# A change to a kernel

A Trainium2 kernel in Tile for eight cores. Each change is traced through the code before it is run; then its result is given, and at the end why.

## The inputs

From the reference program:

~~~python
kernel_name = 'mk_xattn_ffn_d1_seqx_r4_d55149'
~~~

The reference program's inputs, by name, type and shape, before any split over the cores:

~~~text
x: bfloat16 [16, 128, 512]
ctx_1024: bfloat16 [16, 128, 256]
fside_BxSx2_0: bfloat16 [16, 128, 2]
L0_xattn_Wq: bfloat16 [512, 512]
L0_xattn_Wkv: bfloat16 [256, 1024]
L0_xattn_Wout: bfloat16 [512, 512]
L0_xattn_bout: bfloat16 [512]
L0_ffn_gate_w: bfloat16 [16, 512]
L0_ffn_bias: bfloat16 [16]
L0_ffn_shared_w1: bfloat16 [352, 512]
L0_ffn_shared_w3: bfloat16 [352, 512]
L0_ffn_shared_w2: bfloat16 [512, 352]
L0_ffn_w1: bfloat16 [16, 352, 512]
L0_ffn_w3: bfloat16 [16, 352, 512]
L0_ffn_w2: bfloat16 [16, 512, 352]
~~~

## The kernel

This version passes the check below.

~~~python
import math
import numpy as np
from concourse import bass, mybir
BF = mybir.dt.bfloat16
F32 = mybir.dt.float32
I32 = mybir.dt.int32
U32 = mybir.dt.uint32
ALU = mybir.AluOpType
ACT = mybir.ActivationFunctionType
AX = mybir.AxisListType
E_ = mybir.EngineType
NCORE = 8
H = 512
I = 352
E = 16
NB = 2
NH = 32
SLOTS = 6
ITILES = [(0, 128), (128, 128), (256, 96)]
def input_shard_spec():
    ax = ("core_a", "core_b", "hbm")
    return {
        "x": (ax, None, None),
        "ctx_1024": (ax, None, None),
        "fside_BxSx2_0": (ax, None, None),
    }
def _consts():
    k = np.zeros((128, 52), np.float32)
    f = 10000.0 ** (-np.arange(4) / 4.0)
    freq = np.zeros((2, 4, 2), np.float32)
    freq[0] = f[:, None]
    freq[1, :, 0] = -f
    freq[1, :, 1] = f
    k[:, 0:16] = freq.reshape(-1)
    k[:, 16:24] = math.pi / 2
    p = np.arange(128)
    k[:, 33] = (p // 16) % 2
    k[:, 32] = 1 - k[:, 33]
    k[:, 34] = p
    k[:, 35:37] = -0.5
    k[:, 37:52] = np.arange(15)
    return k
def kernel(tc, ins, outs):
    nc = tc.nc
    out = outs[0]
    groups = [list(range(NCORE))]
    NU = SLOTS + 1
    NP = SLOTS // 2
    with (
        tc.sbuf_pool(name="const", bufs=1) as cp,
        tc.sbuf_pool(name="work", bufs=2) as wp,
        tc.sbuf_pool(name="wts", bufs=1) as rp,
        tc.psum_pool(name="pbig", bufs=2) as pbig,
        tc.psum_pool(name="pav", bufs=3) as pav,
        tc.psum_pool(name="pt", bufs=2) as pt,
        tc.psum_pool(name="pw", bufs=1) as pw,
    ):
        bias_bc = cp.tile([128, E], BF, name="bias_bc")
        nc.sync.dma_start(out=bias_bc[:], in_=ins["L0_ffn_bias"][:].unsqueeze(0).broadcast_to([128, E]))
        pos = cp.tile([128, NB, 2], BF, name="pos")
        nc.scalar.dma_start(out=pos[:], in_=ins["fside_BxSx2_0"].rearrange("b p d -> p b d"))
        x_sb = cp.tile([128, NB, H], BF, name="x_sb")
        nc.sync.dma_start(out=x_sb[:], in_=ins["x"].rearrange("b p f -> p b f"))
        kc = cp.tile([128, 52], F32, name="kc")
        nc.gpsimd.dma_start(out=kc[:], in_=nc.inline_tensor(_consts(), name="kconsts")[:, :])
        mask_e, mask_o, iopf, mhalf = (kc[:, 32:33], kc[:, 33:34], kc[:, 34:35], kc[:, 35:37])
        c_sb = cp.tile([128, NB, 256], BF, name="c_sb")
        nc.scalar.dma_start(out=c_sb[:], in_=ins["ctx_1024"].rearrange("b p f -> p b f"))
        wkv = cp.tile([128, 2, 1024], BF, name="wkv")
        nc.sync.dma_start(out=wkv[:], in_=ins["L0_xattn_Wkv"].rearrange("(t p) n -> p t n", p=128))
        wq = cp.tile([128, 4, H], BF, name="wq")
        nc.scalar.dma_start(out=wq[:], in_=ins["L0_xattn_Wq"].rearrange("(t p) n -> p t n", p=128))
        pid = nc.sync.partition_id()
        zz = cp.tile([128, 512], BF, name="zz")
        nc.vector.memset(zz[:], 0.0)
        ident = cp.tile([128, 128], BF, name="ident")
        nc.gpsimd.memset(ident[:], 0.0)
        nc.gpsimd.affine_select(
            out=ident[:], in_=ident[:], pattern=[[-1, 128]], compare_op=ALU.not_equal, fill=1.0, base=0, channel_multiplier=1
        )
        ones = cp.tile([1, 128], BF, name="ones")
        nc.gpsimd.memset(ones[:], 1.0)
        iot = cp.tile([128, E], F32, name="iot")
        nc.gpsimd.iota(iot[:], pattern=[[1, E]], base=0, channel_multiplier=0, allow_small_or_imprecise_dtypes=True)
        wbank = pw.tile([128, 512], F32, name="wbank")
        def warm(n):
            for _ in range(n):
                w = pbig.tile([128, 512], F32, tag="big", name="warm")
                nc.tensor.matmul(w[:], zz[:, 0:128], zz[:], start=True, stop=True)
        def fil(n):
            for _ in range(n):
                nc.tensor.matmul(wbank[:, 0:256], zz[:, 0:128], zz[:, 0:256], start=True, stop=True)
        warm(10)
        with tc.manual_schedule(engines={E_.PE, E_.DVE, E_.Activation, E_.Pool}):
            bias_f = cp.tile([128, E], F32, name="bias_f")
            nc.vector.tensor_copy(bias_f[:], bias_bc[:])
            sbias = cp.tile([128, E], F32, name="sbias")
            sidx = cp.tile([128, E], U32, name="sidx")
            bias_r = cp.tile([128, E], F32, name="bias_r")
            nc.vector.max(sbias[:, 0:8], bias_f[:])
            nc.vector.max_index(sidx[:, 0:8], sbias[:, 0:8], bias_f[:])
            pos_f = cp.tile([128, NB, 2], F32, name="pos_f")
            nc.vector.tensor_copy(pos_f[:], pos[:])
            srec = rp.tile([128, NCORE, I + 192], BF, name="srec")
            prec = [rp.tile([128, NCORE, 2 * I + 384], BF, name=f"prec{q}") for q in range(NP)]
            def w13_ap(u, j, kt, o, n):
                if u == 0:
                    return srec[:, j * 4 + kt, o : o + n]
                q, hf = divmod(u - 1, 2)
                return prec[q][:, hf * 4 + kt, j * I + o : j * I + o + n]
            def w2_ap(u, it, n, h0, hn):
                if u == 0:
                    return srec[0:n, h0 // 64 : (h0 + hn) // 64, I + it * 64 : I + (it + 1) * 64]
                q, hf = divmod(u - 1, 2)
                o = 2 * I + it * 128
                return prec[q][0:n, hf * 4 + h0 // 128 : hf * 4 + (h0 + hn) // 128, o : o + 128]
            kcol = nc.sync.snap((pid % 4) * 128)
            half = nc.sync.snap(pid // 4)
            sn13 = rp.tile([88, 2, 4, 128], BF, name="sn13")
            sn2 = rp.tile([64, I], BF, name="sn2")
            for j, n in enumerate(("L0_ffn_shared_w1", "L0_ffn_shared_w3")):
                nc.sync.dma_start(out=sn13[:, j], in_=ins[n][:, bass.ds(kcol, 128)].rearrange("(j p) h -> p j h", p=88))
            nc.sync.dma_start(out=sn2[:], in_=ins["L0_ffn_shared_w2"][bass.ds(pid * 64, 64), :])
            pn = []
            for q in range(NP):
                e = nc.values_load(
                    sidx[0:1, bass.ds(half + 2 * q, 1)],
                    engines=[mybir.EngineType.SP],
                    min_val=0,
                    max_val=E - 1,
                    skip_runtime_bounds_check_because="index of a value within 16 biases",
                )
                n13 = rp.tile([88, 2, 4, 128], BF, name=f"pn13_{q}")
                n2 = rp.tile([128, I], BF, name=f"pn2_{q}")
                for j, n in enumerate(("L0_ffn_w1", "L0_ffn_w3")):
                    nc.sync.dma_start(
                        out=n13[:, j],
                        in_=ins[n][bass.ds(e, 1), :, bass.ds(kcol, 128)].rearrange("a (j p) h -> p (a j) h", p=88),
                    )
                nc.sync.dma_start(out=n2[:], in_=ins["L0_ffn_w2"][bass.ds(e, 1), bass.ds(kcol, 128), :].rearrange("a h i -> (a h) i"))
                pn.append((n13, n2))
            wout = cp.tile([128, 4, H], BF, name="wout")
            nc.sync.dma_start(out=wout[:], in_=ins["L0_xattn_Wout"].rearrange("(t p) n -> p t n", p=128))
            ssend = rp.tile([128, I + 192], BF, name="ssend")
            psend = [rp.tile([128, 2 * I + 384], BF, name=f"psend{q}") for q in range(NP)]
            nc.gpsimd.memset(ssend[96:128, I + 128 : I + 192], 0.0)
            for t in psend:
                nc.gpsimd.memset(t[96:128, 2 * I + 256 : 2 * I + 384], 0.0)
            pidp = nc.tensor.partition_id()
            hoff = nc.tensor.snap((pidp // 4) * 512)
            ang = cp.tile([128, NB, 2, 2, 4, 2], F32, name="ang")
            for d in range(2):
                nc.vector.tensor_mul(
                    ang[:, :, :, d].rearrange("p b t f c -> p b t (f c)"),
                    kc[:, 0:16].rearrange("p (t f) -> p t f", t=2).unsqueeze(1).broadcast_to([128, NB, 2, 8]),
                    pos_f[:, :, d : d + 1].unsqueeze(3).broadcast_to([128, NB, 2, 8]),
                )
            angf = ang[:].rearrange("p b t d f c -> p (b t d f c)")
            cosv = ang[:, :, 0].rearrange("p b d f c -> p b (d f c)")
            nc.vector.tensor_scalar(cosv, cosv, math.pi / 2, None, ALU.add)
            kf = cp.tile([128, 64], F32, name="kf")
            ki = cp.tile([128, 64], I32, name="ki")
            nc.vector.tensor_scalar(kf[:], angf, 1.0 / (2 * math.pi), None, ALU.mult)
            nc.vector.tensor_copy(ki[:], kf[:])
            nc.vector.tensor_copy(kf[:], ki[:])
            red = cp.tile([128, 64], F32, name="red")
            nc.vector.scalar_tensor_tensor(red[:], kf[:], -2 * math.pi, angf, ALU.mult, ALU.add)
            nc.vector.tensor_scalar(red[:], red[:], math.pi, -math.pi, ALU.min, ALU.max)
            tab = cp.tile([128, NB, 2, 16], BF, name="tab")
            nc.scalar.activation(tab[:].rearrange("p b t f -> p (b t f)"), red[:], ACT.Sin)
            nc.scalar.preload_act_table_set("exp_and_others")
            gate = cp.tile([E, H], BF, name="gate")
            nc.scalar.dma_start(out=gate[:], in_=ins["L0_ffn_gate_w"][:, :])
            bout = cp.tile([1, H], BF, name="bout")
            nc.scalar.dma_start(out=bout[:], in_=ins["L0_xattn_bout"][:].unsqueeze(0))
            perm = cp.tile([E, E], BF, name="perm")
            mva = [cp.tile([128, 2], F32, name=f"mva{b}") for b in range(NB)]
            rsa = [cp.tile([128, 1], F32, name=f"rsa{b}") for b in range(NB)]
            def ln1_stats(b):
                st = wp.tile([128, 6], F32, tag="lnst", name="st")
                nc.vector.bn_stats(st[:], x_sb[:, b])
                nc.vector.bn_aggr(mva[b][:], st[:])
                nc.vector.tensor_scalar(rsa[b][:], mva[b][:, 1:2], 1e-5, None, ALU.add)
                nc.gpsimd.tensor_tensor(rsa[b][:], rsa[b][:], mhalf[:, 0:1], ALU.pow)
            def sort_tail():
                nc.vector.match_replace(bias_r[:], sbias[:, 0:8], bias_f[:], -3.0e38)
                nc.vector.max(sbias[:, 8:16], bias_r[:])
                nc.vector.max_index(sidx[:, 8:16], sbias[:, 8:16], bias_r[:])
                sidx_f = cp.tile([128, E], F32, name="sidx_f")
                nc.vector.tensor_copy(sidx_f[:], sidx[:])
                nc.vector.tensor_scalar(perm[:], sidx_f[0:E, :], iopf[0:E, :], None, ALU.is_equal)
            vaug = [cp.tile([128, NH, 17], BF, name=f"v{b}") for b in range(NB)]
            def pool_setup():
                for b in range(NB):
                    nc.gpsimd.memset(vaug[b][:, :, 16], 1.0)
                nc.gpsimd.tensor_copy(selm[:], ident[0:E, 0:E].unsqueeze(2).broadcast_to([E, E, 128]))
            selm = cp.tile([E, E, 128], BF, name="selm")
            cT = [cp.tile([128, 2, 128], BF, name=f"cT{b}") for b in range(NB)]
            xT = [cp.tile([128, 4, 128], BF, name=f"xT{b}") for b in range(NB)]
            raw = {n: cp.tile([128, H], BF, name=f"raw{n}") for n in ("k0", "q0", "k1", "q1")}
            qT = [cp.tile([128, 4, 128], BF, name=f"qt{b}") for b in range(NB)]
            kE = [cp.tile([128, 4, 128], BF, name=f"ke{b}") for b in range(NB)]
            kO = [cp.tile([128, 4, 128], BF, name=f"ko{b}") for b in range(NB)]
            gT = cp.tile([128, 4, E], BF, name="gT")
            x1 = [cp.tile([128, H], F32, name=f"x1_{b}") for b in range(NB)]
            hT = cp.tile([128, 4, NB, 128], BF, name="hT")
            combT = cp.tile([E, NB, 128], BF, name="combT")
            attn = [cp.tile([128, H], BF, name=f"attn{b}") for b in range(NB)]
            def tslot():
                return pt.tile([128, 512], BF, tag="t", name="pt")[:]
            cps, xps = {}, {}
            def c_pe(b):
                cps[b] = tslot()[:, 0:256].rearrange("p (t c) -> p t c", t=2)
                for t in range(2):
                    nc.tensor.transpose(cps[b][:, t, :], c_sb[:, b, t * 128 : (t + 1) * 128], ident[:])
            def c_dve(b):
                nc.vector.tensor_copy(cT[b][:], cps[b])
            def proj_k(b):
                pk = pav.tile([128, H], F32, tag="a", name=f"pk{b}")
                for t in range(2):
                    nc.tensor.matmul(pk[:], cT[b][:, t, :], wkv[:, t, 0:512], start=(t == 0), stop=(t == 1))
                nc.scalar.copy(raw[f"k{b}"][:], pk[:])
            def xn_dve(b):
                xps[b] = wp.tile([128, H], BF, tag="xn", name=f"xn{b}")
                nc.vector.tensor_scalar(xps[b][:], x_sb[:, b], mva[b][:, 0:1], rsa[b][:], ALU.subtract, ALU.mult)
            def x_pe(b):
                xn = xps[b]
                xps[b] = tslot().rearrange("p (t c) -> p t c", t=4)
                for t in range(4):
                    nc.tensor.transpose(xps[b][:, t, :], xn[:, t * 128 : (t + 1) * 128], ident[:])
            def x_dve(b):
                nc.vector.tensor_copy(xT[b][:], xps[b])
            def proj_q(b):
                pq = pav.tile([128, H], F32, tag="a", name=f"pq{b}")
                for t in range(4):
                    nc.tensor.matmul(pq[:], xT[b][:, t, :], wq[:, t, :], start=(t == 0), stop=(t == 3))
                nc.scalar.copy(raw[f"q{b}"][:], pq[:])
            def front_v(b):
                pv = pav.tile([128, H], F32, tag="a", name=f"pv{b}")
                for t in range(2):
                    nc.tensor.matmul(pv[:], cT[b][:, t, :], wkv[:, t, 512:1024], start=(t == 0), stop=(t == 1))
                nc.scalar.copy(vaug[b][:, :, 0:16], pv[:].rearrange("p (h d) -> p h d", d=16))
            rots, pTs = {}, {}
            def rope_dve(nm, b, mid=None):
                r = raw[nm]
                m1 = wp.tile([128, H], BF, tag="m1", name=f"m1{nm}")
                m2 = wp.tile([128, NH, 8, 2], BF, tag="m2", name=f"m2{nm}")
                nc.vector.tensor_mul(
                    m1[:].rearrange("p (a c) -> p a c", c=16),
                    r[:].rearrange("p (a c) -> p a c", c=16),
                    tab[:, b, 0].unsqueeze(1).broadcast_to([128, NH, 16]),
                )
                rw = r[:].rearrange("p (a f c) -> p a f c", f=8, c=2)
                ts = tab[:, b, 1].rearrange("p (f c) -> p f c", c=2)
                for c in range(2):
                    nc.vector.tensor_mul(m2[:, :, :, c], rw[:, :, :, 1 - c], ts[:, :, c].unsqueeze(1).broadcast_to([128, NH, 8]))
                if mid:
                    mid()
                rots[nm] = rot = wp.tile([128, H], BF, tag="rot", name=f"rot{nm}")
                nc.vector.tensor_add(rot[:], m1[:], m2[:].rearrange("p a b c -> p (a b c)"))
            def rope_pe(nm):
                pTs[nm] = pT = tslot().rearrange("p (t c) -> p t c", t=4)
                for c in range(4):
                    nc.tensor.transpose(pT[:, c, :], rots[nm][:, c * 128 : (c + 1) * 128], ident[:])
            def k_even(b):
                nc.scalar.mul(kE[b][:], pTs[f"k{b}"], mask_e)
            def k_odd(b):
                nc.vector.tensor_scalar(kO[b][:], pTs[f"k{b}"], mask_o, None, ALU.mult)
            def q_done(b):
                nc.vector.tensor_copy(qT[b][:], pTs[f"q{b}"])
            def gates():
                pg = tslot().bitcast(F32)[:, 0:64].rearrange("p (t c) -> p t c", t=4)
                for c in range(4):
                    nc.tensor.matmul(pg[:, c, :], gate[:, c * 128 : (c + 1) * 128], perm[:], start=True, stop=True)
                nc.vector.tensor_copy(gT[:], pg)
            def send_shared(cc):
                wbf = pt.tile([128, 544], BF, tag="t", name="p13s")
                p13 = wbf[:, 0:352].rearrange("p (a b) -> p a b", a=4)
                flat = sn13[:].rearrange("p a j h -> p (a j h)")
                for j in range(4):
                    nc.tensor.transpose(p13[:, j, :], flat[:, bass.ds(hoff + j * 128, 128)], ident[0:88, 0:88])
                p2 = wbf[:, 352:544].rearrange("p (a b) -> p a b", a=3)
                for j, (o, n) in enumerate(ITILES):
                    nc.tensor.transpose(p2[0:n, j, :], sn2[:, o : o + n], ident[0:64, 0:64])
                nc.scalar.copy(ssend[:, 0 : I + 128], wbf[:, 0 : I + 128])
                nc.scalar.copy(ssend[0:96, I + 128 : I + 192], p2[0:96, 2, :])
                inc = cc.remote_dma_broadcast_einops(srec[:], ssend[:], remote_sem=cc.sems[0], repeat="R p f -> S p R f")
                cc.wait_inc(cc.sems[0], inc, acquire=[srec[:]])
            p2s, p13s = {}, {}
            def pair_pe(q):
                n13, n2 = pn[q]
                p13s[q] = pt.tile([128, 704], BF, tag="t", name="p13")
                p13 = p13s[q][:].rearrange("p (a b c) -> p a b c", a=2, b=4)
                for a in range(2):
                    for j in range(4):
                        nc.tensor.transpose(p13[:, a, j, :], n13[:, a, j, :], ident[0:88, 0:88])
                p2s[q] = p2 = tslot()[:, 0:384].rearrange("p (a b) -> p a b", a=3)
                for j, (o, n) in enumerate(ITILES):
                    nc.tensor.transpose(p2[0:n, j, :], n2[:, o : o + n], ident[:])
            def pair_send(cc, q, cp13, cp2):
                d, p2 = psend[q], p2s[q]
                cp13(d[:, 0 : 2 * I], p13s[q][:])
                cp2(d[:, 2 * I : 2 * I + 256], p2[:, 0:2, :].rearrange("p a b -> p (a b)"))
                cp2(d[0:96, 2 * I + 256 : 2 * I + 384], p2[0:96, 2, :])
                inc = cc.remote_dma_broadcast_einops(prec[q][:], d[:], remote_sem=cc.sems[q + 1], repeat="R p f -> S p R f")
                cc.wait_inc(cc.sems[q + 1], inc, acquire=[prec[q][:]])
            exs, avs, pos_ = {}, {}, {}
            def logits(i):
                b, cpair, g = i // 8, i // 4 % 2, i % 4
                lg = pbig.tile([128, 2, 2, 128], F32, tag="big", name="lg")
                for c2 in range(2):
                    c = cpair * 2 + c2
                    for par, kk in ((0, kE[b]), (1, kO[b])):
                        nc.tensor.matmul(
                            lg[:, c2, par, :],
                            kk[32 * g : 32 * g + 32, c, :],
                            qT[b][32 * g : 32 * g + 32, c, :],
                            start=True,
                            stop=True,
                            tile_position=(32 * g, 0),
                        )
                exs[i] = wp.tile([128, 2, 2, 128], BF, tag="ex", name="ex", bufs=6)
                nc.scalar.activation(exs[i][:], lg[:], ACT.Exp, scale=0.25)
            def values(i):
                b, cpair, g = i // 8, i // 4 % 2, i % 4
                if g == 0:
                    avs[i // 4] = pav.tile([128, 16, 17], F32, tag="a", name=f"av{i // 4}")
                av = avs[i // 4]
                for c2 in range(2):
                    for par in range(2):
                        hl = c2 * 8 + g * 2 + par
                        nc.tensor.matmul(
                            av[:, hl, :], exs[i][:, c2, par, :], vaug[b][:, cpair * 16 + hl, :], start=True, stop=True
                        )
            def norm(b, cpair):
                av = avs[b * 2 + cpair]
                if True:
                    rec = wp.tile([128, 16], F32, tag="rec", name="rec")
                    nc.vector.reciprocal(rec[:], av[:, :, 16])
                    nc.vector.tensor_mul(
                        attn[b][:, cpair * 256 : (cpair + 1) * 256].rearrange("p (h d) -> p h d", d=16),
                        av[:, :, 0:16],
                        rec[:].unsqueeze(2).broadcast_to([128, 16, 16]),
                    )
            def out_pre(b):
                po = pav.tile([128, H], F32, tag="a", name=f"po{b}")
                nc.tensor.matmul(po[:], ones[:], bout[:], start=True, stop=False)
                nc.tensor.matmul(po[:], ident[:], x_sb[:, b], start=False, stop=False)
                pos_[b] = po
            def out_half(b, h):
                po = pos_[b]
                pa = tslot()[:, 0:256].rearrange("p (t c) -> p t c", t=2)
                for c in range(2):
                    nc.tensor.transpose(pa[:, c, :], attn[b][:, (h * 2 + c) * 128 : (h * 2 + c + 1) * 128], ident[:])
                aT = wp.tile([128, 2, 128], BF, tag="aT", name="aT")
                nc.vector.tensor_copy(aT[:], pa)
                for c in range(2):
                    nc.tensor.matmul(po[:], aT[:, c, :], wout[:, h * 2 + c, :], start=False, stop=(h == 1 and c == 1))
            def ln2(b):
                po = pos_[b]
                st = wp.tile([128, 6], F32, tag="lnst", name="st")
                mv = wp.tile([128, 2], F32, tag="lnmv", name="mv")
                th = wp.tile([128, 1], F32, tag="lnth", name="th")
                tv = wp.tile([128, 1], F32, tag="lntv", name="tv")
                ti = wp.tile([128, 1], I32, tag="lnti", name="ti")
                rs = wp.tile([128, 1], F32, tag="lnrs", name="rs")
                nc.vector.bn_stats(st[:], po[:])
                nc.vector.bn_aggr(mv[:], st[:])
                nc.vector.tensor_scalar(tv[:], mv[:, 1:2], 1e-5, None, ALU.add)
                nc.vector.tensor_scalar(ti[:], tv[:].bitcast(I32), 1, None, ALU.logical_shift_right)
                nc.vector.tensor_scalar(rs[:].bitcast(I32), ti[:], -1.0, float(0x5F3759DF), ALU.mult, ALU.add)
                nc.vector.tensor_scalar(th[:], tv[:], -0.5, None, ALU.mult)
                for _ in range(3):
                    nc.vector.scalar_tensor_tensor(tv[:], rs[:], rs[:], th[:], ALU.mult, ALU.mult)
                    nc.vector.scalar_tensor_tensor(rs[:], tv[:], 1.5, rs[:], ALU.add, ALU.mult)
                hn = wp.tile([128, H], BF, tag="hn", name="hn")
                nc.vector.tensor_scalar(hn[:], po[:], mv[:, 0:1], rs[:], ALU.subtract, ALU.mult)
                nc.scalar.copy(x1[b][:], po[:])
                hns[b] = hn
            hns = {}
            def h_out(b):
                hn = hns[b]
                ph = tslot().rearrange("p (t c) -> p t c", t=4)
                for c in range(4):
                    nc.tensor.transpose(ph[:, c, :], hn[:, c * 128 : (c + 1) * 128], ident[:])
                nc.vector.tensor_copy(hT[:, :, b, :], ph)
            def route(b):
                pl = tslot().bitcast(F32)[:, 0:E]
                for c in range(4):
                    nc.tensor.matmul(pl, hT[:, c, b, :], gT[:, c, :], start=(c == 0), stop=(c == 3))
                sc = wp.tile([128, E], F32, tag="sc", name="sc")
                nc.scalar.activation(sc[:], pl, ACT.Tanh, scale=0.5)
                nc.vector.tensor_scalar(sc[:], sc[:], 0.5, 0.5, ALU.mult, ALU.add)
                rt = wp.tile([128, E], F32, tag="rt", name="rt")
                nc.vector.tensor_add(rt[:], sc[:], sbias[:])
                m8 = wp.tile([128, 8], F32, tag="m8", name="m8")
                i8 = wp.tile([128, 8], U32, tag="i8", name="i8")
                f8 = wp.tile([128, 2], F32, tag="f8", name="f8")
                nc.vector.max(m8[:], rt[:])
                nc.vector.max_index(i8[:], m8[:], rt[:])
                nc.vector.tensor_copy(f8[:], i8[:, 0:2])
                mk = wp.tile([128, E], F32, tag="mk", name="mk")
                nc.vector.tensor_scalar(mk[:], iot[:], f8[:, 0:1], None, ALU.is_equal)
                nc.vector.scalar_tensor_tensor(mk[:], iot[:], f8[:, 1:2], mk[:], ALU.is_equal, ALU.add)
                sel = wp.tile([128, E], F32, tag="sel", name="sel")
                ssum = wp.tile([128, 1], F32, tag="ssum", name="ssum")
                nc.vector.tensor_mul(sel[:], sc[:], mk[:])
                nc.vector.reduce_sum(ssum[:], sel[:], axis=AX.X)
                cb = wp.tile([128, E], BF, tag="cb", name="cb")
                nc.vector.reciprocal(ssum[:], ssum[:])
                nc.vector.tensor_scalar(cb[:], sel[:], ssum[:], None, ALU.mult)
                pcb = tslot()[0:E, 0:128]
                nc.tensor.transpose(pcb, cb[:], ident[:])
                nc.vector.tensor_copy(combT[:, b, :], pcb)
            hTf = hT[:].rearrange("p c b t -> p c (b t)")
            combf = combT[:].rearrange("p b t -> p (b t)")
            hh = [cp.tile([128, 3, NB, 128], BF, name=f"hh{u}") for u in range(NU)]
            turn = [0]
            def up(u, b0, nb, between=None, defer=False):
                late = []
                n_tok = nb * 128
                tok = slice(b0 * 128, b0 * 128 + n_tok)
                if u > 0:
                    pcw = pt.tile([128, 256], F32, tag="t", name="pcw")[:, 0:n_tok]
                    nc.tensor.matmul(pcw, selm[:, u - 1, :], combf[:, tok], start=True, stop=True)
                    cw = wp.tile([128, n_tok], BF, tag="cw", name="cw")
                    nc.scalar.copy(cw[:], pcw)
                for it, (o, n) in enumerate(ITILES):
                    if between and it in between:
                        between[it]()
                    turn[0] ^= 1
                    if turn[0]:
                        pab = pbig.tile([128, 2, n_tok], F32, tag="big", name="pab")
                    else:
                        pab = pav.tile([128, 2, n_tok], F32, tag="a", name="pab")
                    for j in range(2):
                        for kt in range(4):
                            nc.tensor.matmul(
                                pab[0:n, j, :], w13_ap(u, j, kt, o, n), hTf[:, kt, tok], start=(kt == 0), stop=(kt == 3)
                            )
                    s = wp.tile([128, n_tok], BF, tag="s", name="s", bufs=4)
                    nc.scalar.activation(s[0:n], pab[0:n, 0, :], ACT.Silu)
                    def mults(s=s, n=n, it=it, pab=pab):
                        if u > 0:
                            nc.vector.tensor_mul(s[0:n], s[0:n], cw[0:n])
                        nc.vector.tensor_mul(
                            hh[u][0:n, it, b0 : b0 + nb, :].rearrange("p b t -> p (b t)"), s[0:n], pab[0:n, 1, :]
                        )
                    late.append(mults)
                    if not defer:
                        late.pop()()
                return late
            act, dve = nc.scalar.copy, nc.vector.tensor_copy
            def run(fs):
                for f in fs:
                    f()
            def step(i, nf=1):
                values(i)
                if i + 2 < 16:
                    logits(i + 2)
                fil(nf)
            with tc.collective(
                replica_groups=groups, shared_outs=[srec[:]] + [t[:] for t in prec], sems=NP + 1
            ) as cc:
                ln1_stats(0)
                c_pe(0)
                c_dve(0)
                c_pe(1)
                fil(8)
                ln1_stats(1)
                c_dve(1)
                pool_setup()
                proj_k(0)
                fil(4)
                xn_dve(0)
                x_pe(0)
                proj_k(1)
                fil(6)
                rope_dve("k0", 0, lambda: x_dve(0))
                proj_q(0)
                fil(4)
                rope_pe("k0")
                xn_dve(1)
                k_even(0)
                front_v(0)
                x_pe(1)
                rope_dve("q0", 0, lambda: k_odd(0))
                x_dve(1)
                send_shared(cc)
                fil(4)
                rope_pe("q0")
                q_done(0)
                logits(0)
                logits(1)
                proj_q(1)
                rope_dve("k1", 1)
                step(0)
                rope_pe("k1")
                k_even(1)
                k_odd(1)
                step(1)
                pair_pe(0)
                pair_send(cc, 0, dve, dve)
                rope_dve("q1", 1)
                front_v(1)
                step(2)
                rope_pe("q1")
                q_done(1)
                step(3)
                norm(0, 0)
                step(4)
                sort_tail()
                step(5)
                gates()
                out_pre(0)
                step(6)
                out_half(0, 0)
                step(7)
                norm(0, 1)
                step(8)
                out_half(0, 1)
                pair_pe(1)
                pair_send(cc, 1, dve, dve)
                step(9)
                ln2(0)
                step(10)
                step(11)
                norm(1, 0)
                h_out(0)
                step(12)
                pair_pe(2)
                pair_send(cc, 2, dve, dve)
                step(13)
                nc.scalar.preload_act_table(ACT.Silu)
                out_pre(1)
                route(0)
                step(14)
                out_half(1, 0)
                step(15)
                norm(1, 1)
                late = up(0, 0, 1, defer=True)
                out_half(1, 1)
                run(late)
                ln2(1)
                up(1, 0, 1)
                h_out(1)
                up(0, 1, 1)
                route(1)
                up(1, 1, 1)
            for u in range(2, NU - 2):
                up(u, 0, 2)
            HC = H // 2
            osb = [cp.tile([128, HC], BF, name=f"osb{i}") for i in range(2 * NB)]
            every = [cp.tile([128, NCORE, HC], BF, name=f"every{i}") for i in range(2 * NB)]
            outv = out.rearrange("(r b) p (c f) -> b c p r f", r=NCORE, b=NB, c=2)
            with tc.collective(replica_groups=groups, shared_outs=[t[:] for t in every], sems=2 * NB) as cc:
                for b in range(NB):
                    for u in range(NU - 2, NU):
                        up(u, b, 1)
                    for c in range(2):
                        i = b * 2 + c
                        y = pav.tile([128, HC], F32, tag="a", name=f"y{i}")
                        for u in range(NU):
                            for it, (o, n) in enumerate(ITILES):
                                nc.tensor.matmul(
                                    y[:],
                                    hh[u][0:n, it, b, :],
                                    w2_ap(u, it, n, c * HC, HC),
                                    start=(u == 0 and it == 0),
                                    stop=(u == NU - 1 and it == 2),
                                )
                        nc.vector.tensor_add(osb[i][:], y[:], x1[b][:, c * HC : (c + 1) * HC])
                        inc = cc.remote_dma_broadcast_einops(every[i][:], osb[i][:], remote_sem=cc.sems[i], repeat="R p f -> S p R f")
                        cc.wait_inc(cc.sems[i], inc, acquire=[every[i][:]])
            for b in range(NB):
                for c in range(2):
                    nc.sync.dma_start(out=outv[b, c], in_=every[b * 2 + c][:])
~~~

## The check

Each version is built for the chip and then run in the instruction-level simulator with its race detector on. The run must end, and the outputs must be finite and agree with the reference within bounds. A version can fail by a data race, a semaphore race, a deadlock, NaN or inf, wrong values, a read of memory that it has not written, or a refusal by the build. The simulator fills memory that was never written with NaN and refuses most reads of bytes that still belong to an earlier tile. Tile gives a tile its slot at its first write; tiles of one tag take their slots in the order in which the code first writes them, while other ready work may be reordered; a deadlock over slots is found when the kernel is built. The race detector takes semaphore waits and drains, with what follows from them, as order. Queue order serves between TensorE's matmuls and transposes, except in the row-tile case below; on another engine it does not order a compute instruction's write after an earlier compute instruction's read, whatever the distance. It also counts as data races, when nothing orders them, two engines on one PSUM bank and 32-partition quadrant, reads included; two matmuls from different row tiles of one tiling mode into one bank and quadrant; and two Pool instructions in which different Q7 cores both read or both write the same 16 partitions, the cores being counted from each operand's start partition. A wait on an engine's compute instruction covers its earlier compute instructions. Most reads of SBUF or PSUM bytes last written under another tensor's name are refused, padding included.

## Change 1, to the kernel above

~~~diff
--- before.py
+++ after.py
@@ -264,6 +264,10 @@
                     nc.tensor.transpose(pT[:, c, :], rots[nm][:, c * 128 : (c + 1) * 128], ident[:])
             def k_even(b):
                 nc.scalar.mul(kE[b][:], pTs[f"k{b}"], mask_e)
+            def k_odd_act(b):
+                nc.scalar.mul(kO[b][:], pTs[f"k{b}"], mask_o)
+            def k_even_dve(b):
+                nc.vector.tensor_scalar(kE[b][:], pTs[f"k{b}"], mask_e, None, ALU.mult)
             def k_odd(b):
                 nc.vector.tensor_scalar(kO[b][:], pTs[f"k{b}"], mask_o, None, ALU.mult)
             def q_done(b):
@@ -273,8 +277,9 @@
                 for c in range(4):
                     nc.tensor.matmul(pg[:, c, :], gate[:, c * 128 : (c + 1) * 128], perm[:], start=True, stop=True)
                 nc.vector.tensor_copy(gT[:], pg)
-            def send_shared(cc):
-                wbf = pt.tile([128, 544], BF, tag="t", name="p13s")
+            shp = {}
+            def shared_pe():
+                shp[0] = wbf = pt.tile([128, 544], BF, tag="t", name="p13s")
                 p13 = wbf[:, 0:352].rearrange("p (a b) -> p a b", a=4)
                 flat = sn13[:].rearrange("p a j h -> p (a j h)")
                 for j in range(4):
@@ -282,8 +287,10 @@
                 p2 = wbf[:, 352:544].rearrange("p (a b) -> p a b", a=3)
                 for j, (o, n) in enumerate(ITILES):
                     nc.tensor.transpose(p2[0:n, j, :], sn2[:, o : o + n], ident[0:64, 0:64])
+            def shared_send(cc):
+                wbf = shp[0]
                 nc.scalar.copy(ssend[:, 0 : I + 128], wbf[:, 0 : I + 128])
-                nc.scalar.copy(ssend[0:96, I + 128 : I + 192], p2[0:96, 2, :])
+                nc.scalar.copy(ssend[0:96, I + 128 : I + 192], wbf[0:96, I + 128 : I + 192])
                 inc = cc.remote_dma_broadcast_einops(srec[:], ssend[:], remote_sem=cc.sems[0], repeat="R p f -> S p R f")
                 cc.wait_inc(cc.sems[0], inc, acquire=[srec[:]])
             p2s, p13s = {}, {}
@@ -466,70 +473,74 @@
                 c_pe(0)
                 c_dve(0)
                 c_pe(1)
-                fil(8)
+                fil(2)
                 ln1_stats(1)
                 c_dve(1)
                 pool_setup()
                 proj_k(0)
-                fil(4)
+                fil(3)
                 xn_dve(0)
                 x_pe(0)
                 proj_k(1)
-                fil(6)
-                rope_dve("k0", 0, lambda: x_dve(0))
+                fil(2)
+                x_dve(0)
+                rope_dve("k0", 0)
                 proj_q(0)
-                fil(4)
                 rope_pe("k0")
                 xn_dve(1)
                 k_even(0)
+                k_odd_act(0)
+                rope_dve("q0", 0)
+                fil(2)
+                shared_pe()
                 front_v(0)
-                x_pe(1)
-                rope_dve("q0", 0, lambda: k_odd(0))
-                x_dve(1)
-                send_shared(cc)
-                fil(4)
+                fil(8)
+                shared_send(cc)
                 rope_pe("q0")
                 q_done(0)
+                x_pe(1)
+                x_dve(1)
+                fil(2)
                 logits(0)
                 logits(1)
                 proj_q(1)
                 rope_dve("k1", 1)
                 step(0)
+                pair_pe(0)
                 rope_pe("k1")
-                k_even(1)
+                step(1)
+                k_even_dve(1)
                 k_odd(1)
-                step(1)
-                pair_pe(0)
                 pair_send(cc, 0, dve, dve)
                 rope_dve("q1", 1)
+                step(2)
                 front_v(1)
-                step(2)
+                step(3)
                 rope_pe("q1")
                 q_done(1)
-                step(3)
                 norm(0, 0)
                 step(4)
                 sort_tail()
                 step(5)
+                out_pre(0)
+                pair_pe(1)
+                pair_send(cc, 1, dve, dve)
+                step(6)
                 gates()
-                out_pre(0)
-                step(6)
-                out_half(0, 0)
                 step(7)
                 norm(0, 1)
+                out_half(0, 0)
                 step(8)
+                step(9)
                 out_half(0, 1)
-                pair_pe(1)
-                pair_send(cc, 1, dve, dve)
-                step(9)
+                step(10)
                 ln2(0)
-                step(10)
                 step(11)
                 norm(1, 0)
-                h_out(0)
-                step(12)
                 pair_pe(2)
                 pair_send(cc, 2, dve, dve)
+                step(12)
+                h_out(0)
                 step(13)
                 nc.scalar.preload_act_table(ACT.Silu)
                 out_pre(1)
~~~

### Trace

1. The hunks, in order.
 - `k_odd_act(b)` and `k_even_dve(b)` are new: the odd mask of K on ScalarE into `kO[b]`, the even mask on VectorE into `kE[b]`. Both read the `pTs["k.."]` tile (PSUM tag "t").
 - `send_shared` becomes `shared_pe` (7 transposes into a "t" tile kept in `shp[0]`) and `shared_send` (two ScalarE copies into `ssend`, then the broadcast on `cc.sems[0]`). The second copy now addresses `wbf[0:96, 480:544]`.
 - Main sequence: smaller `fil` counts; `x_dve(0)` moves before `rope_dve("k0", 0)`; `k_odd_act(0)` replaces the `mid` call; `shared_pe`, `shared_send`, `x_pe(1)` and `x_dve(1)` move.
 - `pair_pe(0)` moves before `rope_pe("k1")`, while `pair_send(cc, 0, dve, dve)` stays after `k_even_dve(1)` and `k_odd(1)`.
 - `front_v(1)`, `rope_pe("q1")`, `q_done(1)`, `pair_pe(1)` with its send, `gates`, `out_half(0, *)`, `ln2(0)`, `pair_pe(2)` with its send and `h_out(0)` shift among the steps.

2. New operands. `k_odd_act` is `nc.scalar.mul(kO[b][:], pTs[...], mask_o)`: a PSUM bf16 read, an SBUF bf16 write and a [128, 1] fp32 scale, the same form as `k_even`. `k_even_dve` has the form of `k_odd` with `mask_e = kc[:, 32:33]`. The Trainium skill's PSUM page allows both engines to read PSUM at any dtype. Both are legal.

3. Does the rewritten slice name the same bytes? `p2 = wbf[:, 352:544]` with a = 3 gives b = 64, so `p2[0:96, 2, :]` is columns 352 + 128 = 480 to 544. `I + 128 = 480` and `I + 192 = 544`. They are equal. The first copy covers 0:480 on 128 partitions, as before; its partitions 88–127 of the first 352 columns are as in the passing code, with identical extents. The memset of `ssend[96:128, 480:544]` is unchanged.

4. Slots of tag "t". `pt` is opened with `bufs=2`. The largest tile, [128, 704] bf16, is 1408 B, so each slot is one 2 KiB bank. The pools take 2 + 3 + 2 + 1 = 8 banks, all of PSUM, so "t" has exactly two slots. `tc.manual_schedule(engines={E_.PE, E_.DVE, E_.Activation, E_.Pool})` keeps those four queues in the written order.

 First writes on TensorE, with the last reader of each tile:
 - T1 `c_pe(0)`: `c_dve(0)`.
 - T2 `c_pe(1)`: `c_dve(1)`.
 - T3 `x_pe(0)`: needs T1 free; read by `x_dve(0)`.
 - T4 `rope_pe("k0")`: needs T2 free; read by `k_even(0)` and `k_odd_act(0)`.
 - T5 `shared_pe`: needs T3 free; read by the copies of `shared_send`.
 - T6 `rope_pe("q0")`: needs T4 free; read by `q_done(0)`.
 - T7 `x_pe(1)`: needs T5 free; read by `x_dve(1)`.

 For T4, VectorE has run `c_dve(1)` before `xn_dve(0)`. For T6, the ScalarE order is the `q0` copy, `k_even(0)`, `k_odd_act(0)`, the `front_v(0)` copy, then the `shared_send` copies, and none of these waits on T6. For T7, the ScalarE copies precede the exponentials of `logits(0)`. Up to here every release precedes, or is independent of, the new write.

5. The next stretch, as written:
 `step(0)`, `pair_pe(0)`, `rope_pe("k1")`, `step(1)`, `k_even_dve(1)`, `k_odd(1)`, `pair_send(cc, 0, dve, dve)`.

 `pair_pe(0)` first writes two "t" tiles. T8 is `p13s[0] = pt.tile([128, 704], BF, tag="t", ...)` and takes the slot that `q_done(0)` frees from T6. T9 is `p2s[0] = tslot()[...]` and takes the slot that `x_dve(1)` frees from T7. Both slots now hold pair data.

 `rope_pe("k1")` then does `pTs[nm] = pT = tslot()` and its first transpose writes T10. Which instruction frees T8 or T9? Their readers are only in `pair_send`: `cp13(d[:, 0 : 2 * I], p13s[q][:])` reads T8, and the two `cp2(...)` lines read T9. With `dve, dve` all three are VectorE `tensor_copy` instructions.

6. Can those copies run before T10 is written? On VectorE the written order is the `rope_dve("k1", 1)` operations, `k_even_dve(1)`, `k_odd(1)`, then the three pair copies. `k_even_dve(1)` is `nc.vector.tensor_scalar(kE[b][:], pTs[f"k{b}"], mask_e, ...)`, and it reads T10. So:
 - T10's first transpose on TensorE waits for the release of T8, thus for the `cp13` copy.
 - The `cp13` copy stands behind `k_even_dve(1)` in the VectorE order.
 - `k_even_dve(1)` waits for the transposes into T10.

 The cycle is closed. The Trainium skill's PSUM page gives VectorE a strict FIFO queue, so the copy cannot overtake on the engine, and VectorE is among the manually ordered engines, so the scheduler does not move it either.

7. Could another path release a slot? T9 is freed only by the later `cp2` copies, so taking it instead leads to the same cycle. `step(1)` comes after `rope_pe("k1")` on TensorE and touches "big", "a" and "ex", not "t". `rots["k1"]` has been formed, so the missing thing is only the slot. In the earlier order `rope_pe("k1")`, `k_even(1)` and `k_odd(1)` all stood before `pair_pe(0)`, and `pair_send` followed `pair_pe(0)` directly, so no third "t" tile was opened while both pair tiles were unread. The cycle does not depend on timing.

8. The remaining "t" moves. `pair_pe(1)` is followed at once by its send, and `step(6)` after it opens no "t" tile; `gates` then waits only on copies already queued. `pair_pe(2)` with its send precedes `step(12)` and `h_out(0)`. `out_half(0, 0)` and `out_half(0, 1)` each open one tile and copy it at once. `rope_pe("q1")` is read by `q_done(1)` next. None of these opens a third tile while two are unread.

9. Tag "a", three slots. The order near the change is pq1, av0 (step 0), pv1 (`front_v(1)`, now after step 2), av1 (step 4), po0 (`out_pre(0)`, after step 5), av2 (step 8), av3 (step 12). av0 is freed by `norm(0, 0)` before step 4, pv1 by its ScalarE copy, av1 by `norm(0, 1)` after step 7, and po0 by `ln2(0)` after step 10. When av3 is opened, av2 has its `norm(1, 0)` already queued. No cycle here.

10. Data order of the other moves. `logits(8)` is issued in `step(6)`, after `q_done(1)` and both masks of `k1`. `values(8)` runs in `step(8)`, after `front_v(1)`. `gates` comes after `sort_tail`, which writes `perm`, and `route(0)` still follows `gates`. `ln2(0)` follows `out_half(0, 1)`, and `h_out(0)` follows `ln2(0)`. All writers come first. The collective's semaphores keep one send each: sems 0, 1, 2 and 3.

11. Weighing. The operands, slices and data order hold. The one fault is the wait cycle over the two "t" slots between `rope_pe("k1")` on TensorE and the VectorE order `k_even_dve(1)` … `pair_send(cc, 0, dve, dve)`. It arises on every schedule that keeps the written engine order, and a slot deadlock is found while the kernel is built, before any data moves. The forecast is a deadlock.

Verdict before the run: it deadlocks (chance of passing: 4 in 100).

### Result

The version deadlocked.

~~~text
concourse.bass_interp.DeadlockException: Deadlock detected!
Tile pt_443 (needed by I-444, InstMatmult from kernel.py::264) is waiting for a slot of tag 't' of pool 'pt' (bufs=2); all of that tag's slots are held by p13_430, pt_439.
If the tiles on a line above must be live at the same time, raise bufs= for their tag or give some of them another tag.
Core 0, ins I-445, InstMatmult from kernel.py::264 deadlocked waiting for instruction I-444, InstMatmult from kernel.py::264 to start in instruction I-445
Core 0, ins I-446, InstMatmult from kernel.py::264 deadlocked waiting for instruction I-444, InstMatmult from kernel.py::264 to start in instruction I-446
Core 0, ins I-448, InstMatmult from kernel.py::339 deadlocked waiting for instruction I-447, InstMatmult from kernel.py::264 to start in instruction I-448
Core 0, ins I-449, InstMatmult from kernel.py::339 deadlocked waiting for instruction I-448, InstMatmult from kernel.py::339 to start in instruction I-449
Core 0, ins I-450, InstMatmult from kernel.py::339 deadlocked waiting for instruction I-449, InstMatmult from kernel.py::339 to start in instruction I-450
Core 0, ins I-450, InstMatmult from kernel.py::339 deadlocked waiting for instruction I-448, InstMatmult from kernels/tile_own_2
~~~

## Trying a fix

Steps 5 to 7 found it: pt_443 is T10, the holders p13_430 and pt_439 are T8 and T9, and I-444 is the first transpose of `rope_pe("k1")`. The message's end is cut. Opening T10 before `pair_pe(0)` lets `k_odd(1)` free its slot before the pair copies.

~~~diff
--- before.py
+++ after.py
@@ -507,6 +507,6 @@
                 rope_dve("k1", 1)
                 step(0)
+                rope_pe("k1")
                 pair_pe(0)
-                rope_pe("k1")
                 step(1)
                 k_even_dve(1)
~~~

The k1 tile takes a free slot, and the first pair tile takes the other. The second pair tile waits for `k_odd(1)`, which needs only transposes already issued and stands before the pair copies on VectorE. `step(1)` follows on TensorE and feeds neither mask, so no cycle remains. The count stays at two slots, and no tile is added. The later moves of "t" and "a" were recounted without a third unread "t" tile; a hidden fault among them is the remaining risk. Chance of passing: 91 in 100.

The patched version passed the check.

The run confirms that the patched order builds and passes; the patched version was not run on a chip. The patch cures the fault. It gives up the start of `pair_pe(0)` ahead of `rope_pe("k1")`, and the `p2s[0]` transposes now hold `step(1)` until `k_odd(1)` has read its tile. By the code, `pair_pe(0)` could instead follow `step(1)`.

## Why change 1 failed

The deciding rule comes from the check's text: a tile takes its slot at its first write, in the written order within its tag, and waits while all of the tag's slots are held. `tc.manual_schedule` keeps TensorE and VectorE in written order, so no reordering can open the cycle. Of the earlier order, the patch restores only `rope_pe("k1")` before `pair_pe(0)`. The masks may stay after `pair_pe(0)`; in the patched order they precede the pair copies on VectorE.

On a chip. The build stops while the instructions are being ordered, so no program exists and nothing reaches a chip.

The trace in hindsight. The forecast of a deadlock was right. Steps 5 to 7 decided it, and they hold. The message's printed part shows the slot wait and the TensorE waits but not the VectorE leg, which rests on the code.

The patched version keeps the other moves of the change in place and passes. For the simulator this bears out steps 2, 3 and 8 to 10 taken together: the new mask operands, the rewritten `ssend` slice, the later "t" tiles, the order of tag "a" and the data order. No run tested those moves one by one.

To carry over. When a manually scheduled sequence moves a tile-producing block ahead of another that shares its tag, count the tiles still unread against `bufs`, and check that the instructions freeing them are not queued behind a reader of the tile still waiting for a slot.
